# A change to a kernel

A Trainium2 kernel in raw Bass. Each change is traced through the code before it is run; then its result is given, and at the end why.

## The inputs

From the reference program:

~~~python
kernel_name = 'mk_seq_preln_d2_jaxref_r8_2b0eb3'
~~~

The reference program's inputs, by name, type and shape:

~~~text
L0_attn_x: float32 [4, 1024, 128]
L0_attn_ln1_g: float32 [128]
L0_attn_ln1_b: float32 [128]
L0_attn_Wq: float32 [128, 1024]
L0_attn_bq: float32 [1024]
L0_attn_Wk: float32 [128, 1024]
L0_attn_bk: float32 [1024]
L0_attn_Wv: float32 [128, 1024]
L0_attn_bv: float32 [1024]
L0_attn_Wg: float32 [128, 1024]
L0_attn_bg: float32 [1024]
L0_attn_decay_logit: float32 [16]
L0_attn_Wo: float32 [1024, 128]
L0_attn_bo: float32 [128]
L0_attn_ln2_g: float32 [128]
L0_attn_ln2_b: float32 [128]
L0_attn_W1: float32 [128, 512]
L0_attn_b1: float32 [512]
L0_attn_W2: float32 [512, 128]
L0_attn_b2: float32 [128]
L0_ffn_Wg: float32 [128, 16]
L0_ffn_bg: float32 [16]
L0_ffn_bias: float32 [16]
L0_ffn_W1: float32 [16, 128, 256]
L0_ffn_b1: float32 [16, 256]
L0_ffn_W2: float32 [16, 256, 128]
L0_ffn_b2: float32 [16, 128]
L1_attn_Wq: float32 [128, 128]
L1_attn_bq: float32 [128]
L1_attn_Wk: float32 [128, 128]
L1_attn_bk: float32 [128]
L1_attn_Wv: float32 [128, 128]
L1_attn_bv: float32 [128]
L1_attn_Wo: float32 [128, 128]
L1_attn_bo: float32 [128]
L1_ffn_Wq: float32 [128, 128]
L1_ffn_bq: float32 [128]
L1_ffn_Wk: float32 [128, 128]
L1_ffn_bk: float32 [128]
L1_ffn_Wv: float32 [128, 128]
L1_ffn_bv: float32 [128]
L1_ffn_Wo: float32 [128, 128]
L1_ffn_bo: float32 [128]
L1_ffn_Wg: float32 [128, 8]
L1_ffn_bg: float32 [8]
L1_ffn_W1: float32 [8, 128, 512]
L1_ffn_b1: float32 [8, 512]
L1_ffn_W2: float32 [8, 512, 128]
L1_ffn_b2: float32 [8, 128]
L1_ffn_g1: float32 [128]
L1_ffn_be1: float32 [128]
L1_ffn_g2: float32 [128]
L1_ffn_be2: float32 [128]
~~~

## The kernel

This version passes the check below. Parts that the changes do not touch are left out, as marked.

~~~python
import numpy as np
import concourse.bass as bass
from concourse import mybir
from contextlib import ExitStack, contextmanager
F32 = mybir.dt.float32
F32R = mybir.dt.float32r
U32 = mybir.dt.uint32
ALU = mybir.AluOpType
ACT = mybir.ActivationFunctionType
AX = mybir.AxisListType
B, L, D = 4, 1024, 128
P = 128
NT = L // P
HALF = 512
NH = L // HALF
TPH = HALF // P
CH = 16 * 64 // P
FF = 512 // P
HEADS, DH = 16, 8
GH = 4
NG = HEADS // GH
GR = GH * DH
# ... lines 23 to 29 stand in the diff
COLS, at = {}, 0
for name, n in (("ln1_g", 1), ("ln1_b", 1), ("bq", CH), ("bk", CH), ("bv", CH), ("bg", CH), ("decay", CH),
                ("ln2_g", 1), ("ln2_b", 1), ("b1", FF),
                ("att0_bq", 1), ("att0_bk", 1), ("att0_bqr", 1), ("att0_bkr", 1),
                ("att1_bq", 1), ("att1_bk", 1), ("att1_bqr", 1), ("att1_bkr", 1)):
    COLS[name] = (at, at + n)
    at += n
NCOLS = at
ROWS = {name: i for i, name in enumerate(("bo", "b2", "att0_bv", "att0_bo", "att1_bv", "att1_bo",
                                          "g1", "be1", "g2", "be2"))}
GATES = {name: i for i, name in enumerate(("moe0_bg", "moe0_bias", "moe1_bg"))}
FIRST_LOADS = 12
INV = 8
# ... lines 43 to 51 left out
def stage(nc, *names):
    with ExitStack() as ctx:
        sems = [ctx.enter_context(nc.semaphore(n)) for n in names]
# ... lines 55 to 57 left out
        first = 0
        for n in range(1, len(numbers) + 1):
            if n == len(numbers) or numbers[n] != numbers[n - 1] + 1:
                nc.gpsimd.sem_clear(range(numbers[first], numbers[n - 1] + 1))
                first = n
        nc.all_engine_barrier()
def chain(eng, sem):
    done = [0]
    def link(ins):
        done[0] += 1
        ins.then_inc(sem, 1)
        eng.wait_ge(sem, done[0])
    return link
NORM = ("step", "var_ready", "std_ready", "tile_ready", "turned", "y_copied")
def norm_vector(dve, t, sems, src, dst, twice=None, row_gain=None, row_shift=None):
    step, var_ready, std_ready, tile_ready = sems[:4]
    link = chain(dve, step)
    ways = 1 if twice is None else 2
    var, std, rstd, tmp = (t[k][:, 0:ways, :] for k in ("var", "std", "rstd", "tmp"))
    for i in range(NT):
        last = dve.bn_stats(t["stats"][:, i, :], src[:, i, :])
    link(last)
    for i in range(NT):
        last = dve.bn_aggr(t["mv"][:, i, :], t["stats"][:, i, :])
    link(last)
    last = dve.tensor_scalar(t["var"][:, 0, :], t["mv"][:, :, 1], EPS, None, ALU.add)
    if twice is not None:
        last = dve.tensor_scalar(t["var"][:, 1, :], t["mv"][:, :, 1], 1 + EPS, EPS * EPS, ALU.mult, ALU.add)
# ... lines 86 to 92 left out
    for way, to in ((1, twice), (0, dst)):
        if to is None:
            continue
        for i in range(NT):
            last = dve.tensor_scalar(to[:, i, :], src[:, i, :], t["mv"][:, i, 0:1], t["rstd"][:, way, i:i + 1],
# ... lines 98 to 104 left out
def norm_scalar_root(act, t, sems, ways=1):
    act.wait_ge(sems[1], 1)
    act.activation(t["std"][:, 0:ways, :], t["var"][:, 0:ways, :], ACT.Sqrt).then_inc(sems[2], 1)
def norm_scalar_copy(act, t, sems, dst_t, gain=None, shift=None, bank0=0):
    turned, y_copied = sems[4:6]
    for h in range(NH):
        act.wait_ge(turned, TPH * (h + 1))
        out, bank = dst_t[:, h * HALF:(h + 1) * HALF], t["psum"][:, bank0 + h, :]
        if gain is None:
            act.activation(out, bank, ACT.Copy).then_inc(y_copied, 1)
        else:
            act.activation(out, bank, ACT.Identity, scale=gain, bias=shift).then_inc(y_copied, 1)
def norm_tensor(pe, t, sems, dst, bank0=0):
    for i in range(NT):
        pe.wait_ge(sems[3], i + 1)
        pe.transpose(t["psum"][:, bank0 + i // TPH, (i % TPH) * P:(i % TPH + 1) * P], dst[:, i, :],
                     t["ident"][:, :]).then_inc(sems[4], 1)
def split_inputs(act, t, sems, high):
    for h in range(NH):
        act.wait_ge(sems[5], h + 1)
        s = slice(h * HALF, (h + 1) * HALF)
        act.activation(t["y_high"][:, s], t["y_f"][:, s], ACT.Copy).then_inc(high, 1)
def take_low_inputs(dve, t, high):
    for h in range(NH):
# ... lines 129 to 134 stand in the diff
        def _(sp):
            sp.wait_ge(t["first_loaded"], 16 * (FIRST_LOADS - 4))
        @block.vector
        def _(dve):
            norm_vector(dve, t, sems, t["x"](), t["xn"], twice=t["yn"])
            for i in range(4):
                dve.wait_ge(w_high, i + 1)
                dve.tensor_tensor(w.low[:, i, :], t["ffh"][:, i, :], w.high[:, i, :].bitcast(F32),
                                  ALU.subtract)
            take_low_inputs(dve, t, high)
        @block.scalar
        def _(act):
            norm_scalar_root(act, t, sems, 2)
            act.wait_ge(t["weights_loaded"], 16 * 4)
            for i in range(4):
                act.activation(w.high[:, i, :], t["ffh"][:, i, :], ACT.Copy).then_inc(w_high, 1)
            norm_scalar_copy(act, t, sems, t["y_f"], t["col"]("ln1_g"), t["col"]("ln1_b"))
            split_inputs(act, t, sems, high)
        @block.tensor
        def _(pe):
            norm_tensor(pe, t, sems, t["yn"])
def recurrence(nc, t, w):
    units = [(c, h) for c in range(CH) for h in range(NH)]
    NB, LAG, BANKS = 3, 2, 6
    psum, col = t["psum"], t["col"]
    with stage(nc, *NORM, "proj_done", "act_used", "dve_used", "scanned", "gated", "out_done", "x_added", "x_summed") as \
            (block, *sems, proj_done, act_used, dve_used, scanned, gated, out_done, x_added, x_summed):
        @block.tensor
        def _(pe):
            def project(u):
                c, h = units[u]
                for i, m in enumerate((2, 1, 3, 0)):
# ... lines 167 to 170 left out
                    for k, (a, y) in enumerate(((w.high, "y_high"), (w.high, "y_low"), (w.low, "y_high"))):
                        last = pe.matmul(psum[:, n % BANKS, :], a[:, m, c * P:(c + 1) * P],
                                         t[y][:, h * HALF:(h + 1) * HALF], start=(k == 0), stop=(k == 2))
                    last.then_inc(proj_done, 1)
            def output(u):
                c, h = units[u]
                pe.wait_ge(gated, u + 1)
                for i in range(TPH):
                    last = pe.matmul(psum[:, BANKS + h, i * P:(i + 1) * P], t["gated"][:, u % NB, i * P:(i + 1) * P],
# ... lines 180 to 187 left out
            norm_tensor(pe, t, sems, t["xn"])
# ... lines 189 to 202 left out
            norm_scalar_copy(act, t, sems, t["y_t"], col("ln2_g"), col("ln2_b"))
# ... lines 204 to 226 left out
                dve.scalar_tensor_tensor(t["x2"][:, s, :], psum[:, BANKS + h, :].rearrange("p (a d) -> p a d", d=D),
                                         64 ** -0.5, t["x2"][:, s, :], ALU.mult, ALU.add).then_inc(x_summed, 1)
            dve.wait_ge(x_summed, NH)
            norm_vector(dve, t, sems, t["x2"], t["xn"])
        @block.gpsimd
        def _(pool):
            pool.tensor_tensor(t["x2"][:, :, :], t["xn"][:, :, :], t["row"]("bo"), ALU.add).then_inc(x_added, 1)
            for u in range(len(units)):
                pool.wait_ge(scanned, u + 1)
                pool.wait_ge(dve_used, 2 * u + 2)
                if u >= NB:
                    pool.wait_ge(out_done, u - NB + 1)
                pool.tensor_tensor(t["gated"][:, u % NB, :], t["state"][:, u % 2, :], t["qg"][:, u % 2, :],
                                   ALU.mult).then_inc(gated, 1)
def feed_forward(nc, t, w):
    psum, col = t["psum"], t["col"]
# ... lines 243 to 271 left out
        def _(pool):
            link = chain(pool, x_step)
            link(pool.tensor_tensor(t["x"](), t["x"](), t["x2"][:, :, :], ALU.add))
            link(pool.tensor_tensor(t["x"](), t["x"](), t["row"]("b2"), ALU.add))
# ... lines 276 to 286 left out
    lg, mx, ix, sel, wt, tmp = (t[k] for k in ("lg", "mx8", "ix8", "sel", "wt", "tmp2"))
# ... lines 288 to 296 left out
        last = dve.max(mx[:, i, :], lg[:, i, :])
    link(last)
    for i in range(B * NT):
        last = dve.max_index(ix[:, i, :], mx[:, i, :], lg[:, i, :])
# ... lines 301 to 313 left out
    psum, T, TE = t["psum"], B * NT, B * NT * E
    lg, sel, oh0, oh1, both, pos, cnt, upto = (t[k] for k in ("lg", "sel", "oh0", "oh1", "both", "pos", "cnt", "upto"))
    per, end, base = t["per"], t["end"], t["base"]
# ... lines 317 to 321 left out
        def _(act):
            act.wait_ge(to_exp, 1)
            if layer:
                act.activation(lg[:, :, :], lg[:, :, :], ACT.Exp).then_inc(exped, 1)
            else:
                act.activation(t["tmp2"][:, :, 1], t["tmp2"][:, :, 0], ACT.Exp).then_inc(exped, 1)
        @block.tensor
        def _(pe):
            pe.wait_ge(both_ready, 1)
            both_flat = both[:, :, :].rearrange("p t e -> p (t e)")
            pe.matmul(psum[:, 0, 0:TE], t["before"][:, :], both_flat, start=True, stop=True)
            pe.matmul(psum[:, 1, 0:TE], t["ones"][:, :], both_flat, start=True, stop=True).then_inc(counted, 1)
# ... lines 334 to 371 left out
    psum, T = t["psum"], B * NT
    sel, hi, lo, G = t["sel"], t["hi"], t["lo"], INV
# ... lines 374 to 396 left out
        def _(pe):
            for n in range(pairs):
                if n % G == 0:
                    pe.wait_ge(lo_ready, n // G + 1)
                pe.wait_ge(hi_ready, n + 1)
                last = pe.matmul(psum[:, 2, 0:tiles], t["lo_hot"][:, (n // G) % 2, n % G, :],
                                 t["hi_hot"][:, n % (2 * G), 0:tiles], start=(n == 0), stop=(n == pairs - 1))
                last.then_inc(used, 1)
def expert_tiles(nc, t, tiles, F, func):
    psum, W1, W2, B1 = t["psum"], 0, F * P, 2 * F * P
    B2 = B1 + F
    NX, NST = PLACES, 3
    with stage(nc, "staged", "turned", "x_ready", "hidden", "activated", "y_done", "y_ready",
# ... lines 410 to 415 left out
        def _(pool):
            for i in range(tiles):
                if i >= NX:
                    pool.wait_ge(turned, i - NX + 1)
                pool.indirect_dma_start(t["x_in"][:, i % NX, :], None, t["n_rows"],
                                        bass.IndirectOffsetOnAxis(ap=t["token_of"][:, i:i + 1], axis=0))\
                    .then_inc(gathered[i % NX], 16)
        @block.sync
        def _(sp):
            for i in range(tiles):
                sp.wait_ge(y_ready, i + 1)
                sp.dma_start(t["answers"][i * P:(i + 1) * P, :], t["y_out"][:, i % NX, :]).then_inc(stored[i % NX], 16)
            for i in range(tiles - NX, tiles):
                sp.wait_ge(stored[i % NX], 16 * (i // NX + 1))
        @block.tensor
        def _(pe):
            def turn(i):
                pe.wait_ge(gathered[i % NX], gathers[i % NX] + 16 * (i // NX + 1))
                if i >= 2:
                    pe.wait_ge(x_ready, i - 1)
                pe.transpose(psum[:, i % 2, 0:P], t["x_in"][:, i % NX, :], t["ident"][:, :]).then_inc(turned, 1)
# ... lines 437 to 463 left out
        def _(act):
            for i in range(tiles):
                act.wait_ge(hidden, i + 1)
                if i >= 2:
                    act.wait_ge(y_done, i - 1)
                for f in range(F):
                    act.activation(t["hid"][:, i % 2, f, :], psum[:, 2 + i % 2, f * P:(f + 1) * P], func,
                                   bias=t["stage"][:, i % NST, B1 + f:B1 + f + 1]).then_inc(activated, 1)
# ... lines 472 to 488 left out
                dve.tensor_copy(t["stage"][:, i % NST, :], t["ew"][:, bass.ds(e, 1), :]
                                .rearrange("p a c -> p (a c)")).then_inc(staged, 1)
# ... lines 491 to 493 left out
                    x_copy(i)
                if i >= 2:
                    y_copy(i - 2)
                if i + 1 < tiles:
                    stage_weights(i + 1)
def fetch(pool, t, b):
    for i in range(NT):
        for k in range(2):
            pool.indirect_dma_start(t["back"][:, b % 2, i, k, :], None, t["answers"],
# ... lines 503 to 519 stand in the diff
        def _(sp):
            sp.wait_ge(sems[3], NT)
            sp.dma_start(t["n_rows"][bass.ds(b * L, L), :].rearrange("(i p) d -> p i d", p=P),
                         t["xn"][:, :, :]).then_inc(stored, 16)
            sp.wait_ge(stored, 16)
        if layer == 1:
            @block.gpsimd
            def _(pool):
                pool.wait_ge(sems[3], NT)
                pool.tensor_copy(t["n_view"](), t["xn"][:, :, :])
        @block.scalar
        def _(act):
            norm_scalar_root(act, t, sems)
            norm_scalar_copy(act, t, sems, t["y_t"])
        @block.tensor
        def _(pe):
            norm_tensor(pe, t, sems, t["xn"])
            for i in range(NT):
                pe.wait_ge(sems[5], i // TPH + 1)
                last = pe.matmul(t["psum"][:, 2, i * E:(i + 1) * E], t["y_t"][:, i * P:(i + 1) * P],
                                 w.gate[layer][:, 0:E], start=True, stop=True)
            last.then_inc(done, 1)
        @block.vector
        def _(dve):
            norm_vector(dve, t, sems, src, t["xn"], row_gain=row_gain, row_shift=row_shift)
            v = t["lg"][:, bass.ds(b * NT, NT), :]
            dve.wait_ge(done, 1)
            dve.tensor_tensor(v, t["psum"][:, 2, 0:NT * E].rearrange("p (t e) -> p t e", e=E),
                              t["grow"](f"moe{layer}_bg", E), ALU.add).then_inc(logit_step, 1)
            if layer == 0:
                dve.wait_ge(logit_step, 1)
# ... lines 551 to 557 stand in the diff
                sp.wait_ge(added, h + 1)
                sp.dma_start(t["out_v"][b, :, h * TPH:(h + 1) * TPH, :], x(h * TPH, TPH))\
                    .then_inc(t["out_stored"], 16)
        @block.gpsimd
        def _(pool):
            if b + 1 < B:
                fetch(pool, t, b + 1)
                pool.wait_ge(t["fetched"], t["fetches"])
        @block.scalar
        def _(act):
# ... lines 568 to 670 stand in the diff
S_BANK, NS = 0, 3
M_BANK, NM = 3, 4
O_BANK = 7
STEPS = NH * NT
LEAD = 24
QUARTER = HALF // 2
UH = UN // NH
WARM = 8
GROUPS = B * NG
def fill_plan():
    plan = [[] for _ in range(GROUPS * STEPS + 8)]
    first = [("max", *divmod(u, UN), k) for u in range(LEAD) for k in range(2)]
# ... lines 683 to 686 left out
    for g in range(GROUPS):
# ... lines 688 to 692 left out
        if g % NG == NG - 1:
            s = STEPS * (g + 1)
            plan[s + 3] += [("turn_o", g // NG, h, 0) for h in range(NH)]
            plan[s + 5] += [("project", g // NG, h, 0) for h in range(NH)]
    return first, plan
def attention(nc, t, w, layer, a):
    psum = t["psum"]
    first, plan = fill_plan()
    fills = first + [f for at in plan for f in at]
    number = {f: n for n, f in enumerate(fills)}
    by_act = [f[0] == "turn_o" for f in fills]
    nsteps = GROUPS * STEPS
    heads = ((2, 0), (3, 1))
    units = [j for _ in range(NT) for step in range(2) for j in heads[step]]
# ... lines 707 to 724 stand in the diff
                    sp.dma_start(a["ks"][r, n, j % KM, :].bitcast(F32), t["parts"][b, 1, h0 + j, :, :])\
                        .then_inc(loaded[n], 16)
            def store_maxima(g, h):
                sp.wait_ge(turned, NH * g + h + 1)
                r = ROWS_QK - 1
                sp.dma_start(a["qs"][r:P:GR, g % NKF, h * HALF:(h + 1) * HALF].bitcast(F32)
                             .rearrange("r (i c) -> r i c", c=P), a["m_row"][:, h, :].bitcast(F32)).then_inc(row[h], 16)
# ... lines 732 to 739 left out
        def _(pe):
# ... lines 741 to 749 left out
            def fill(f):
                kind, g, u, k = f
# ... lines 752 to 766 left out
                elif kind == "turn_out":
                    pe.wait_ge(out_copied, NH * g + u + 1)
                    for i in range(TPH):
                        last = pe.transpose(psum[:, bank, i * P:(i + 1) * P], a["o_raw"][:, u, i * P:(i + 1) * P],
# ... lines 771 to 795 left out
            def weigh(s, part):
# ... lines 797 to 803 left out
                for j in range(GH):
                    last = pe.matmul(psum[GR * j:GR * j + VW, O_BANK, q],
# ... lines 806 to 839 left out
        def _(act):
            def copy_out(g, h):
                act.wait_ge(weighed, STEPS * g + NT * (h + 1))
                if g:
                    act.wait_ge(filled, number["turn_out", g - 1, h, 0] + 1)
                act.activation(a["o_raw"][:, h, :], psum[:, O_BANK, :], ACT.Copy).then_inc(out_copied, 1)
            def copy_o(b):
                for h in range(NH):
                    act.wait_ge(filled, number["turn_o", b, h, 0] + 1)
# ... lines 849 to 855 stand in the diff
                    if j == 0 and s >= NP // GH:
                        act.wait_ge(weighed, s - NP // GH + 1)
                    act.wait_ge(scored, n + 1)
                    act.activation(a["p"][:, n % NP, :], psum[:, S_BANK + n % NS, :], ACT.Exp, scale=DH ** -0.5)\
                        .then_inc(exped, 1)
                    if j == 2 and s and s % NT == 0:
                        copy_out((s - 1) // STEPS, (s - 1) % STEPS // NT)
                if s % (NG * STEPS) == 3 and s > STEPS:
                    copy_o(s // (NG * STEPS) - 1)
            copy_out(GROUPS - 1, NH - 1)
            copy_o(B - 1)
        @block.vector
        def _(dve):
            recips = 0
            for n, (kind, g, u, k) in enumerate(fills):
# ... lines 871 to 874 left out
                if kind == "max":
                    i, j = place(u)
                    c = UH * (i // TPH) + TPH * j + i % TPH
                    dve.tensor_reduce(a["mh"][:, g % 2, c, k:k + 1], psum[:, bank, :], AX.X, ALU.max).then_inc(used, 1)
                    if (u % UH, k) == (UH - 1, 1):
                        h = u // UH
                        dve.wait_ge(used, n + 1 - sum(by_act[:n + 1]))
                        dve.tensor_reduce(a["mx"][:, g % 2, UH * h:UH * (h + 1)], a["mh"][:, g % 2, UH * h:UH * (h + 1), :],
                                          AX.X, ALU.max).then_inc(merged, 1)
                elif kind == "turn_max":
                    if g:
                        dve.wait_ge(row[u], 16 * g)
                    dve.tensor_copy(a["m_row"][:, u, :], psum[0:UH, bank, 0:P]).then_inc(turned, 1)
                    dve.wait_ge(turned, NH * g + u + 1)
                    dve.sem_inc(used, 1)
                elif kind == "turn_out":
                    out = psum[:, bank, :].rearrange("p (i j c) -> p i j c", i=TPH, j=GH)
                    recips += 1
                    dve.reciprocal(a["rs"][:, recips % 2, :, :], out[:, :, :, DH]).then_inc(recip, 1)
                    dve.wait_ge(recip, recips)
                    o = a["o"][:, u * TPH:(u + 1) * TPH, (g % NG) * GR:(g % NG + 1) * GR]\
                        .rearrange("p i (j c) -> p i j c", c=DH)
                    dve.tensor_tensor(o, out[:, :, :, 0:DH],
# ... lines 898 to 903 stand in the diff
    pass
def build(nc, x_in, cols_in, rows_in, gates_in, ident_in, cos_in, sin_in, w0_in, wo_in, w1_in, w2_in,
          att_in, gate_in, consts_in, moe0_in, moe1_in, out):
    with ExitStack() as ctx:
        names = {}
        def sb(name, shape, dt=F32, where=ctx):
            names[name] = names.get(name, 0) + 1
            return where.enter_context(nc.sbuf_tensor(f"{name}_{names[name]}", shape, dt))
        t = {}
        t["psum"] = ctx.enter_context(nc.psum_tensor("psum", [P, 8, HALF], F32))
        for name in ("xn", "x2"):
            t[name] = sb(name, [P, NT, D])
        x_all, n_all = sb("x_all", [P, B * NT, D]), sb("n_all", [P, B * NT, D])
        t["y_t"] = sb("y_t", [P, L])
        cols, rows, gates = sb("cols", [P, NCOLS]), sb("rows", [P, len(ROWS), D]), sb("gates", [P, len(GATES), 16])
        t["rows"] = rows
        t["ident"] = sb("ident", [P, P])
        t["parts"] = nc.dram_tensor("qk_parts", [B, 2, HEADS, ROWS_QK, L], F32).ap()
        t["moe_loaded"] = ctx.enter_context(nc.semaphore("moe_loaded"))
        t["weights_loaded"] = ctx.enter_context(nc.semaphore("weights_loaded"))
        t["first_loaded"] = ctx.enter_context(nc.semaphore("first_loaded"))
        t["decay"] = sb("decay", [P, CH])
        t["stats"], t["mv"] = sb("stats", [P, NT, 6]), sb("mv", [P, NT, 2])
        for name in ("var", "std", "rstd", "tmp"):
            t[name] = sb(name, [P, 2, NT])
        t["col"] = lambda name, i=0: cols[:, COLS[name][0] + i:COLS[name][0] + i + 1]
        t["row"] = lambda name: rows[:, ROWS[name]:ROWS[name] + 1, :].to_broadcast([P, NT, D])
        t["grow"] = lambda name, E: gates[:, GATES[name]:GATES[name] + 1, 0:E].to_broadcast([P, NT, E])
        w = Weights()
        att = sb("att", [P, 2, 6, P])
# ... lines 934 to 944 stand in the diff
        def view(tiles, b):
            return lambda i=0, n=NT: tiles[:, bass.ds(b * NT + i, n), :]
        x_v = x_in.rearrange("b (i p) d -> p (b i) d", p=P)
        with stage(nc, "loaded") as (block, loaded):
            @block.sync
            def _(sp):
                for to, of in ((x_all[:, 0:NT, :], x_v[:, 0:NT, :]), (cols[:, :], cols_in), (t["ident"][:, :], ident_in)):
                    sp.dma_start(to, of).then_inc(loaded, 16)
                sp.wait_ge(loaded, 48)
            @block.scalar
            def _(act):
                act.wait_ge(loaded, 48)
                lo, hi = COLS["decay"]
                act.activation(t["decay"][:, :], cols[:, lo:hi], ACT.Sigmoid)
# ... lines 959 to 988 left out
        def mixture(layer, E, F, func, tiles, prepare):
            W, T = 2 * F * P + F + D, B * NT
            with ExitStack() as scope:
# ... lines 992 to 1005 left out
                t["stage"] = sb("stage", [P, 3, W], where=scope)
                t["hi"], t["lo"] = sb("hi", [P, T, 2], where=scope), sb("lo", [P, T, 2], where=scope)
# ... lines 1008 to 1017 left out
                for eng in (nc.vector, nc.tensor, nc.gpsimd):
                    eng.wait_ge(t["moe_loaded"], 32 * (layer + 1))
                route(nc, t, layer, E, tiles)
                invert(nc, t, tiles)
                expert_tiles(nc, t, tiles, F, func)
        def fetch_first(scope):
            t["back"] = sb("back", [P, 2, NT, 2, D], where=scope)
            t["mixed"] = sb("mixed", [P, NT, D], where=scope)
            with stage(nc) as (block,):
                @block.gpsimd
                def _(pool):
                    fetch(pool, t, 0)
# ... lines 1030 to 1083 stand in the diff
                lambda b: gate_logits(nc, t, w, 1, b, 8, t["n_view"](), t["row"]("g1"), t["row"]("be1")))
        experts.close()
        with ExitStack() as scope:
            fetch_first(scope)
            for b in range(B):
                t["x"], t["n_view"] = view(x_all, b), view(n_all, b)
                finish(nc, t, b)
            nc.sync.wait_ge(t["out_stored"], 16 * NH * B)
def layout(i):
# ... lines 1093 to 1111 left out
    rows = {"bo": "L0_attn_bo", "b2": "L0_attn_b2", "att0_bv": "L1_attn_bv", "att0_bo": "L1_attn_bo",
            "att1_bv": "L1_ffn_bv", "att1_bo": "L1_ffn_bo", "g1": "L1_ffn_g1", "be1": "L1_ffn_be1",
            "g2": "L1_ffn_g2", "be2": "L1_ffn_be2"}
    row = np.stack([i[rows[n]] for n in ROWS])
# ... lines 1116 to 1120 left out
    att = []
    for wq, wk, wv, wo in ((i["L1_attn_Wq"].T, i["L1_attn_Wk"].T, i["L1_attn_Wv"].T, i["L1_attn_Wo"].T),
                           (i["L1_ffn_Wq"], i["L1_ffn_Wk"], i["L1_ffn_Wv"], i["L1_ffn_Wo"])):
# ... lines 1124 to 1158 left out
~~~

## The check

Each version is built for the chip and then run in the instruction-level simulator with its race detector on. The run must end, and the outputs must be finite and agree with the reference within bounds. A version can fail by a data race, a semaphore race, a deadlock, NaN or inf, wrong values, a read of memory that it has not written, or a refusal by the build. The simulator fills memory that was never written with NaN and refuses most reads of bytes that still belong to an earlier tile.

## Change 1, to the kernel above

~~~diff
--- before.py
+++ after.py
@@ -23,7 +23,7 @@
 VE = DH + 1
 VW = 32
 ROWS_QK = 3 * DH + 1
-PART_STORES = 6
+PAIRS = 3
 KT = 64
 KM = KT // GR
 EPS = 1e-5
@@ -129,6 +129,25 @@
         dve.wait_ge(high, h + 1)
         s = slice(h * HALF, (h + 1) * HALF)
         dve.tensor_tensor(t["y_low"][:, s], t["y_f"][:, s], t["y_high"][:, s].bitcast(F32), ALU.subtract)
+def norm_steps(dve, t, link, sems, nth, src, dst):
+    var_ready, std_ready, tile_ready = sems
+    var, std, rstd, tmp = (t[k][:, 0:1, :] for k in ("var", "std", "rstd", "tmp"))
+    for i in range(NT):
+        last = dve.bn_stats(t["stats"][:, i, :], src[:, i, :])
+    link(last)
+    for i in range(NT):
+        last = dve.bn_aggr(t["mv"][:, i, :], t["stats"][:, i, :])
+    link(last)
+    dve.tensor_scalar(t["var"][:, 0, :], t["mv"][:, :, 1], EPS, None, ALU.add).then_inc(var_ready, 1)
+    dve.wait_ge(std_ready, nth + 1)
+    link(dve.reciprocal(rstd, std))
+    link(dve.tensor_tensor(tmp, rstd, rstd, ALU.mult))
+    link(dve.tensor_tensor(tmp, tmp, var, ALU.mult))
+    link(dve.tensor_scalar(tmp, tmp, -0.5, 1.5, ALU.mult, ALU.add))
+    link(dve.tensor_tensor(rstd, rstd, tmp, ALU.mult))
+    for i in range(NT):
+        dve.tensor_scalar(dst[:, i, :], src[:, i, :], t["mv"][:, i, 0:1], t["rstd"][:, 0, i:i + 1],
+                          ALU.subtract, ALU.mult).then_inc(tile_ready, 1)
 def recurrence_start(nc, t, w):
     with stage(nc, *NORM, "high", "w_high") as (block, *sems, high, w_high):
         @block.sync
@@ -503,17 +522,15 @@
                                     bass.IndirectOffsetOnAxis(ap=t["slot_of"][:, b * NT + i, k:k + 1], axis=0))\
                 .then_inc(t["fetched"], 16)
             t["fetches"] += 16
-def combine(dve, t, b, copied, mixed, out, base):
-    dve.tensor_copy(t["w_now"][:, :, :], t["wt"][:, bass.ds(b * NT, NT), :]).then_inc(copied, 1)
-    dve.wait_ge(copied, 1)
+def combine(dve, t, b, mixed, out, base, done=0):
     for i in range(NT):
-        dve.scalar_tensor_tensor(t["mixed"][:, i, :], t["back"][:, b % 2, i, 0, :], t["w_now"][:, i, 0:1],
+        dve.scalar_tensor_tensor(t["mixed"][:, i, :], t["back"][:, b % 2, i, 0, :], t["wt"][:, b * NT + i, 0:1],
                                  base(i, 1).rearrange("p a d -> p (a d)"), ALU.mult, ALU.add).then_inc(mixed, 1)
     for i in range(NT):
-        dve.wait_ge(mixed, i + 1)
+        dve.wait_ge(mixed, done + i + 1)
         dve.scalar_tensor_tensor(out(i, 1).rearrange("p a d -> p (a d)"), t["back"][:, b % 2, i, 1, :],
-                                 t["w_now"][:, i, 1:2], t["mixed"][:, i, :], ALU.mult, ALU.add).then_inc(mixed, 1)
-    dve.wait_ge(mixed, 2 * NT)
+                                 t["wt"][:, b * NT + i, 1:2], t["mixed"][:, i, :], ALU.mult, ALU.add).then_inc(mixed, 1)
+    dve.wait_ge(mixed, done + 2 * NT)
 def gate_logits(nc, t, w, layer, b, E, src, row_gain=None, row_shift=None):
     with stage(nc, *NORM, "done", "logit_step", "stored") as (block, *sems, done, logit_step, stored):
         @block.sync
@@ -551,7 +568,7 @@
                 dve.tensor_tensor(v, v, t["grow"]("moe0_bias", E), ALU.add)
 def finish(nc, t, b):
     xn, x2, x = t["xn"], t["x2"], t["x"]
-    with stage(nc, *NORM, "copied", "mixed", "added") as (block, *sems, copied, mixed, added):
+    with stage(nc, *NORM, "mixed", "added") as (block, *sems, mixed, added):
         @block.sync
         def _(sp):
             for h in range(NH):
@@ -568,103 +585,163 @@
             norm_scalar_root(act, t, sems)
         @block.vector
         def _(dve):
-            combine(dve, t, b, copied, mixed, lambda i, n: xn[:, i:i + n, :], t["n_view"])
+            combine(dve, t, b, mixed, lambda i, n: xn[:, i:i + n, :], t["n_view"])
             norm_vector(dve, t, sems, xn, x2, row_gain=t["row"]("g2"), row_shift=t["row"]("be2"))
             dve.wait_ge(sems[3], NT)
             for h in range(NH):
                 dve.tensor_tensor(x(h * TPH, TPH), x(h * TPH, TPH), x2[:, h * TPH:(h + 1) * TPH, :],
                                   ALU.add).then_inc(added, 1)
-def attention_inputs(nc, t, w, layer, a, b):
+def wait_for_pair(eng, t, layer, pair):
+    uses = len(range(pair % PAIRS, 2 * B, PAIRS))
+    eng.wait_ge(t["pair_stored"][pair % PAIRS], 48 * (layer * uses + pair // PAIRS + 1))
+def attention_inputs(nc, t, w, layer, a):
     psum, col = t["psum"], t["col"]
     wq, wk, wqr, wkr, wv, wo = w.att[layer]
-    jobs = [(k, h) for k in range(2) for h in range(NH)]
-    with stage(nc, *NORM, "proj_done", "rot_used", "summed", "high", "low", "v_done", "rot_a", "copied", "mixed") as \
-            (block, *sems, proj_done, rot_used, summed, high, low, v_done, rot_a, copied, mixed):
-        stored, before = t["parts_stored"], PART_STORES * 16 * (B * layer + b)
+    jobs = [(b, k, h) for b in range(B) for k in range(2) for h in range(NH)]
+    JB = 2 * NH
+    T_BANK, V_BANK = 6, 4
+    with stage(nc, "loaded", "row_set", "rows_stored", "mixed", "step", "var_ready", "std_ready", "tile_ready", "turned",
+               "y_copied", "proj_done", "rot_a", "rot_used", "summed", "high", "low", "v_done", "v_used") as \
+            (block, loaded, row_set, rows_stored, mixed, step, var_ready, std_ready, tile_ready, turned,
+             y_copied, proj_done, rot_a, rot_used, summed, high, low, v_done, v_used):
         @block.sync
         def _(sp):
-            for k, (first, second, third) in enumerate((("qh", "qh", "ql"), ("kh", "kl", "kh"))):
-                for i, part in enumerate((first, second, third)):
-                    sp.wait_ge(low if part in ("ql", "kl") else high, NH * (k + 1))
-                    sp.dma_start(t["parts"][b, k, :, i * DH:(i + 1) * DH, :],
-                                 a[part][:, :].bitcast(F32)).then_inc(stored, 16)
+            sp.dma_start(t["cos"][:, :], a["cos_in"]).then_inc(loaded, 16)
+            sp.dma_start(t["sin"][:, :], a["sin_in"]).then_inc(loaded, 16)
+            if layer == 0:
+                sp.wait_ge(row_set, 2)
+                for b in range(B):
+                    for k, name in enumerate(("ra", "rb")):
+                        sp.dma_start(t["parts"][b, k, :, ROWS_QK - 1, :].rearrange("h (a c) -> h a c", a=2),
+                                     a[name][0:HEADS, :, :]).then_inc(rows_stored, 16)
+            for b in range(B):
+                for k in range(2):
+                    pair = 2 * b + k
+                    for i, kind in enumerate((("hi", "hi", "lo"), ("hi", "lo", "hi"))[k]):
+                        sp.wait_ge(high if kind == "hi" else low, NH * (pair + 1))
+                        sp.dma_start(t["parts"][b, k, :, i * DH:(i + 1) * DH, :],
+                                     a[kind][:, pair % PAIRS, :].bitcast(F32)).then_inc(t["pair_stored"][pair % PAIRS], 16)
         @block.tensor
         def _(pe):
-            norm_tensor(pe, t, sems, t["xn"], 6)
-            for n, (k, h) in enumerate(jobs):
-                if n >= 2:
-                    pe.wait_ge(rot_used, n - 1)
-                pe.wait_ge(sems[5], h + 1)
-                for i, m in enumerate(((wq, wqr), (wk, wkr))[k]):
-                    pe.matmul(psum[:, 2 * (n % 2) + i, :], m, t["y_t"][:, h * HALF:(h + 1) * HALF],
-                              start=True, stop=True).then_inc(proj_done, 1)
-            for i in range(NT):
-                last = pe.matmul(psum[:, 4 + i // TPH, (i % TPH) * P:(i % TPH + 1) * P], t["y_t"][:, i * P:(i + 1) * P],
-                                 wv, start=True, stop=True)
-                if i % TPH == TPH - 1:
-                    last.then_inc(v_done, 1)
+            def turn(b):
+                for i in range(NT):
+                    if b and i % TPH == 0:
+                        pe.wait_ge(y_copied, NH * (b - 1) + i // TPH + 1)
+                    pe.wait_ge(tile_ready, NT * b + i + 1)
+                    pe.transpose(psum[:, T_BANK + i // TPH, (i % TPH) * P:(i % TPH + 1) * P], a["norm"][b](i, 1)
+                                 .rearrange("p a d -> p (a d)"), t["ident"][:, :]).then_inc(turned, 1)
+            def project(b):
+                y = a["y"][b % 2]
+                for n in range(JB * b, JB * (b + 1)):
+                    _, k, h = jobs[n]
+                    if n >= 2:
+                        pe.wait_ge(rot_used, n - 1)
+                    pe.wait_ge(y_copied, NH * b + h + 1)
+                    for i, m in enumerate(((wq, wqr), (wk, wkr))[k]):
+                        pe.matmul(psum[:, 2 * (n % 2) + i, :], m, y[:, h * HALF:(h + 1) * HALF],
+                                  start=True, stop=True).then_inc(proj_done, 1)
+                for i in range(NT):
+                    h = i // TPH
+                    if b and i % TPH == 0:
+                        pe.wait_ge(v_used, NH * (b - 1) + h + 1)
+                    last = pe.matmul(psum[:, V_BANK + h, (i % TPH) * P:(i % TPH + 1) * P], y[:, i * P:(i + 1) * P],
+                                     wv, start=True, stop=True)
+                    if i % TPH == TPH - 1:
+                        last.then_inc(v_done, 1)
+            for b in range(B):
+                turn(b)
+                project(b)
         @block.vector
         def _(dve):
+            link = chain(dve, step)
+            def norm(b):
+                if layer == 0:
+                    dve.wait_ge(t["fetched"], t["fetches"] + 16 * 2 * NT * (b + 1))
+                    combine(dve, t, b, mixed, a["x"][b], a["x"][b], 2 * NT * b)
+                norm_steps(dve, t, link, (var_ready, std_ready, tile_ready), b, a["x"][b](), a["norm"][b]())
+            def rotate(b):
+                for n in range(JB * b, JB * (b + 1)):
+                    _, k, h = jobs[n]
+                    s = slice(h * HALF, (h + 1) * HALF)
+                    name = "qk"[k]
+                    dve.wait_ge(proj_done, 2 * n + 1)
+                    if n >= 2:
+                        dve.wait_ge(summed, n - 1)
+                        dve.wait_ge(low, n - 1)
+                    dve.scalar_tensor_tensor(a["ra"][:, n % 2, :], psum[:, 2 * (n % 2), :], col(f"att{layer}_b{name}"),
+                                             t["cos"][:, s], ALU.add, ALU.mult).then_inc(rot_a, 1)
+                    dve.wait_ge(proj_done, 2 * n + 2)
+                    dve.scalar_tensor_tensor(a["rb"][:, n % 2, :], psum[:, 2 * (n % 2) + 1, :],
+                                             col(f"att{layer}_b{name}r"), t["sin"][:, s],
+                                             ALU.add, ALU.mult).then_inc(rot_used, 1)
+                    dve.wait_ge(rot_a, n + 1)
+                    dve.wait_ge(rot_used, n + 1)
+                    dve.tensor_tensor(a["rot"][:, n % 2, :], a["ra"][:, n % 2, :], a["rb"][:, n % 2, :],
+                                      ALU.add).then_inc(summed, 1)
+                bias = t["rows"][:, ROWS[f"att{layer}_bv"]:ROWS[f"att{layer}_bv"] + 1, :].to_broadcast([P, TPH, D])
+                for h in range(NH):
+                    dve.wait_ge(v_done, NH * b + h + 1)
+                    dve.tensor_tensor(t["v_ext"][:, b * NT + h * TPH:b * NT + (h + 1) * TPH, 0:HEADS * VE]
+                                      .rearrange("p i (h c) -> p i h c", c=VE)[:, :, :, 0:DH],
+                                      psum[:, V_BANK + h, :].rearrange("p (i h d) -> p i h d", i=TPH, d=DH),
+                                      bias.rearrange("p i (h d) -> p i h d", d=DH), ALU.add).then_inc(v_used, 1)
             if layer == 0:
-                combine(dve, t, b, copied, mixed, t["x"], t["x"])
-            norm_vector(dve, t, sems, t["x"](), t["xn"])
-            for n, (k, h) in enumerate(jobs):
-                s = slice(h * HALF, (h + 1) * HALF)
-                name = "qk"[k]
-                dve.wait_ge(proj_done, 2 * n + 1)
-                if n >= 2:
-                    dve.wait_ge(summed, n - 1)
-                    dve.wait_ge(low, n - 1)
-                dve.scalar_tensor_tensor(a["ra"][:, n % 2, :], psum[:, 2 * (n % 2), :], col(f"att{layer}_b{name}"),
-                                         t["cos"][:, s], ALU.add, ALU.mult).then_inc(rot_a, 1)
-                dve.wait_ge(proj_done, 2 * n + 2)
-                dve.scalar_tensor_tensor(a["rb"][:, n % 2, :], psum[:, 2 * (n % 2) + 1, :],
-                                         col(f"att{layer}_b{name}r"), t["sin"][:, s],
-                                         ALU.add, ALU.mult).then_inc(rot_used, 1)
-                dve.wait_ge(rot_a, n + 1)
-                dve.wait_ge(rot_used, n + 1)
-                dve.tensor_tensor(a["rot"][:, n % 2, :], a["ra"][:, n % 2, :], a["rb"][:, n % 2, :],
-                                  ALU.add).then_inc(summed, 1)
-            for h in range(NH):
-                dve.wait_ge(v_done, h + 1)
-                bias = t["rows"][:, ROWS[f"att{layer}_bv"]:ROWS[f"att{layer}_bv"] + 1, :].to_broadcast([P, TPH, D])
-                dve.tensor_tensor(t["v_ext"][:, b * NT + h * TPH:b * NT + (h + 1) * TPH, 0:HEADS * VE]
-                                  .rearrange("p i (h c) -> p i h c", c=VE)[:, :, :, 0:DH],
-                                  psum[:, 4 + h, :].rearrange("p (i h d) -> p i h d", i=TPH, d=DH),
-                                  bias.rearrange("p i (h d) -> p i h d", d=DH), ALU.add)
+                dve.memset(a["ra"][0:HEADS, :, :], 0.0).then_inc(row_set, 1)
+                dve.memset(a["rb"][0:HEADS, :, :], -1.0).then_inc(row_set, 1)
+                dve.memset(t["v_ext"][:, :, :], 1.0)
+                dve.memset(a["qs"][:, :, :].bitcast(F32), 0.0)
+                dve.memset(a["ks"][:, :, :, :].bitcast(F32), 0.0)
+            norm(0)
+            dve.wait_ge(loaded, 32)
+            if layer == 0:
+                dve.wait_ge(rows_stored, 16 * 2 * B)
+            for b in range(B):
+                if b + 1 < B:
+                    norm(b + 1)
+                rotate(b)
         @block.gpsimd
         def _(pool):
-            def take_low(n):
-                k, h = jobs[n]
-                s = slice(h * HALF, (h + 1) * HALF)
-                hi, lo = ((a["qh"], a["ql"]), (a["kh"], a["kl"]))[k]
-                pool.wait_ge(high, n + 1)
-                if before:
-                    pool.wait_ge(stored, before)
-                pool.tensor_tensor(lo[:, s], a["rot"][:, n % 2, :], hi[:, s].bitcast(F32),
-                                  ALU.subtract).then_inc(low, 1)
-            if layer == 0 and b + 1 < B:
-                fetch(pool, t, b + 1)
-            if b == B - 1:
-                pool.memset(a["qs"][:, :, :].bitcast(F32), 0.0)
-                pool.memset(a["ks"][:, :, :, :].bitcast(F32), 0.0)
-            pool.wait_ge(sems[3], NT)
-            pool.tensor_tensor(t["sum"](), (t["x"]() if layer == 0 else t["xn"][:, :, :]),
-                               t["row"](f"att{layer}_bo"), ALU.add)
-            for n in range(len(jobs)):
-                take_low(n)
-            if layer == 0 and b + 1 < B:
-                pool.wait_ge(t["fetched"], t["fetches"])
+            def take_low(b):
+                for n in range(JB * b, JB * (b + 1)):
+                    _, k, h = jobs[n]
+                    s = slice(h * HALF, (h + 1) * HALF)
+                    pair = 2 * b + k
+                    pool.wait_ge(high, n + 1)
+                    pool.tensor_tensor(a["lo"][:, pair % PAIRS, s], a["rot"][:, n % 2, :],
+                                       a["hi"][:, pair % PAIRS, s].bitcast(F32), ALU.subtract).then_inc(low, 1)
+            if layer == 0:
+                for b in range(2):
+                    fetch(pool, t, b)
+            for b in range(B):
+                if layer == 0 and b + 2 < B:
+                    pool.wait_ge(mixed, 2 * NT * (b + 1))
+                    fetch(pool, t, b + 2)
+                take_low(b)
         @block.scalar
         def _(act):
-            norm_scalar_root(act, t, sems)
-            norm_scalar_copy(act, t, sems, t["y_t"], bank0=6)
-            for n, (k, h) in enumerate(jobs):
-                s = slice(h * HALF, (h + 1) * HALF)
-                act.wait_ge(summed, n + 1)
-                if before:
-                    act.wait_ge(stored, before)
-                act.activation((a["qh"], a["kh"])[k][:, s], a["rot"][:, n % 2, :], ACT.Copy).then_inc(high, 1)
+            def copy_turned(b):
+                act.wait_ge(var_ready, b + 1)
+                act.activation(t["std"][:, 0:1, :], t["var"][:, 0:1, :], ACT.Sqrt).then_inc(std_ready, 1)
+                if b >= 2:
+                    act.wait_ge(v_done, NH * (b - 1))
+                for h in range(NH):
+                    act.wait_ge(turned, NT * b + TPH * (h + 1))
+                    act.activation(a["y"][b % 2][:, h * HALF:(h + 1) * HALF], psum[:, T_BANK + h, :], ACT.Copy)\
+                        .then_inc(y_copied, 1)
+            def take_high(b):
+                for n in range(JB * b, JB * (b + 1)):
+                    _, k, h = jobs[n]
+                    pair = 2 * b + k
+                    act.wait_ge(summed, n + 1)
+                    if pair >= PAIRS:
+                        wait_for_pair(act, t, layer, pair - PAIRS)
+                    act.activation(a["hi"][:, pair % PAIRS, h * HALF:(h + 1) * HALF], a["rot"][:, n % 2, :], ACT.Copy)\
+                        .then_inc(high, 1)
+            copy_turned(0)
+            for b in range(B):
+                if b + 1 < B:
+                    copy_turned(b + 1)
+                take_high(b)
 UN = GH * NT
 NKF = 4
 NP = 3 * GH
@@ -707,18 +784,24 @@
     def place(u):
         return u // GH, units[u]
     with stage(nc, "loaded0", "loaded1", "loaded2", "loaded3", "row0", "row1", "filled", "used", "turned",
-               "merged", "scored", "exped", "weighed", "out_copied", "recip", "o_copied") as \
+               "merged", "summed", "scored", "exped", "weighed", "out_copied", "recip", "o_copied") as \
             (block, loaded0, loaded1, loaded2, loaded3, row0, row1, filled, used, turned,
-             merged, scored, exped, weighed, out_copied, recip, o_copied):
+             merged, summed, scored, exped, weighed, out_copied, recip, o_copied):
         loaded, row = (loaded0, loaded1, loaded2, loaded3), (row0, row1)
+        @block.gpsimd
+        def _(pool):
+            for b in range(B):
+                v = a["sum"][b]()
+                pool.tensor_tensor(v, v, t["row"](f"att{layer}_bo"), ALU.add).then_inc(summed, 1)
         @block.sync
         def _(sp):
             def load(g):
                 if g >= NKF:
                     sp.wait_ge(scored, GH * STEPS * (g - NKF + 1))
                 b, h0, n = g // NG, (g % NG) * GH, g % NKF
-                if b == B - 1:
-                    sp.wait_ge(t["parts_stored"], PART_STORES * 16 * B * (layer + 1))
+                if g % NG == 0:
+                    for k in range(2):
+                        wait_for_pair(sp, t, layer, 2 * b + k)
                 for j in range(GH):
                     r = slice(GR * j, GR * j + ROWS_QK)
                     sp.dma_start(a["qs"][r, n, :].bitcast(F32), t["parts"][b, 0, h0 + j, :, :]).then_inc(loaded[n], 16)
@@ -849,7 +932,8 @@
                     bank = M_BANK + number["turn_o", b, h, 0] % NM
                     act.activation(t["y_t"][:, h * HALF:(h + 1) * HALF], psum[:, bank, :], ACT.Copy)\
                         .then_inc(o_copied, 1)
-            act.wait_ge(t["parts_stored"], PART_STORES * 16 * B * (layer + 1))
+            for pair in range(2 * B - PAIRS, 2 * B):
+                wait_for_pair(act, t, layer, pair)
             for s in range(nsteps):
                 for j in range(GH):
                     n = GH * s + j
@@ -898,6 +982,7 @@
                                       a["rs"][:, recips % 2, :, :].unsqueeze(3).to_broadcast([P, TPH, GH, DH]),
                                       ALU.mult).then_inc(used, 1)
                 else:
+                    dve.wait_ge(summed, g + 1)
                     v = a["sum"][g](u * TPH, TPH)
                     dve.tensor_tensor(v, psum[:, bank, :].rearrange("p (a d) -> p a d", d=D), v, ALU.add).then_inc(used, 1)
 class Weights:
@@ -934,11 +1019,12 @@
         w.att = [[att[:, i, k, :] for k in range(6)] for i in range(2)]
         gate_w = sb("gate_w", [P, 2, 16])
         w.gate = [gate_w[:, i, :] for i in range(2)]
-        t["wt"], t["w_now"] = sb("wt", [P, B * NT, 2]), sb("w_now", [P, NT, 2])
+        t["wt"] = sb("wt", [P, B * NT, 2])
         t["n_rows"] = nc.dram_tensor("n_rows", [B * L, D], F32).ap()
         t["answers"] = nc.dram_tensor("answers", [SLOT_TILES * P, D], F32).ap()
         t["slot_of"] = sb("slot_of", [P, B * NT, 2], U32)
-        t["parts_stored"], t["out_stored"] = (ctx.enter_context(nc.semaphore(n)) for n in ("parts_stored", "out_stored"))
+        t["out_stored"] = ctx.enter_context(nc.semaphore("out_stored"))
+        t["pair_stored"] = [ctx.enter_context(nc.semaphore(f"pair_stored{i}")) for i in range(PAIRS)]
         t["gathered"] = [ctx.enter_context(nc.semaphore(f"gathered{i}")) for i in range(PLACES)]
         t["gathers"] = [0] * PLACES
         t["fetched"], t["fetches"] = ctx.enter_context(nc.semaphore("fetched")), 0
@@ -1030,54 +1116,34 @@
                     pool.wait_ge(t["fetched"], t["fetches"])
         mixture(0, 16, 2, ACT.Relu, 80, lambda b: gate_logits(nc, t, w, 0, b, 16, t["x"]()))
         experts.close()
-        for layer in range(2):
-            with ExitStack() as scope:
-                a = {}
-                t["v_ext"] = sb("v_ext", [P, B * NT, HEADS * VE + VW - VE], where=scope)
-                a["qs"] = sb("qs", [P, NKF, L], F32R, where=scope)
-                a["ks"] = sb("ks", [P, NKF, KM, L], F32R, where=scope)
-                a["mx"] = sb("mx", [P, 2, UN], where=scope)
-                a["mh"] = sb("mh", [P, 2, UN, 2], where=scope)
-                a["m_row"] = sb("m_row", [UH, NH, P], F32R, where=scope)
-                a["rs"] = sb("rs", [P, 2, TPH, GH], where=scope)
-                target = (x_all, n_all)[layer]
+        with ExitStack() as both:
+            a = {"cos_in": cos_in, "sin_in": sin_in}
+            t["v_ext"] = sb("v_ext", [P, B * NT, HEADS * VE + VW - VE], where=both)
+            a["qs"] = sb("qs", [P, NKF, L], F32R, where=both)
+            a["ks"] = sb("ks", [P, NKF, KM, L], F32R, where=both)
+            a["mx"] = sb("mx", [P, 2, UN], where=both)
+            a["mh"] = sb("mh", [P, 2, UN, 2], where=both)
+            a["m_row"] = sb("m_row", [UH, NH, P], F32R, where=both)
+            a["rs"] = sb("rs", [P, 2, TPH, GH], where=both)
+            a["x"], a["norm"] = [view(x_all, b) for b in range(B)], [view(n_all, b) for b in range(B)]
+            a["o"] = t["x2"]
+            for layer in range(2):
+                a["sum"] = (a["x"], a["norm"])[layer]
                 with ExitStack() as inner:
                     t["cos"], t["sin"] = sb("cos", [P, L], where=inner), sb("sin", [P, L], where=inner)
-                    for name in ("qh", "ql", "kh", "kl"):
-                        a[name] = sb(name, [P, L], F32R, where=inner)
+                    for name in ("hi", "lo"):
+                        a[name] = sb(name, [P, PAIRS, L], F32R, where=inner)
                     for name in ("ra", "rb", "rot"):
                         a[name] = sb(name, [P, 2, HALF], where=inner)
-                    with stage(nc, "loaded", "row_set", "rows_stored") as (block, loaded, row_set, rows_stored):
-                        @block.sync
-                        def _(sp):
-                            sp.dma_start(t["cos"][:, :], cos_in).then_inc(loaded, 16)
-                            sp.dma_start(t["sin"][:, :], sin_in).then_inc(loaded, 16)
-                            if layer == 0:
-                                sp.wait_ge(row_set, 2)
-                                for b in range(B):
-                                    for k, name in enumerate(("ra", "rb")):
-                                        sp.dma_start(t["parts"][b, k, :, ROWS_QK - 1, :].rearrange("h (a c) -> h a c", a=2),
-                                                     a[name][0:HEADS, :, :]).then_inc(rows_stored, 16)
-                                sp.wait_ge(rows_stored, 16 * 2 * B)
-                            sp.wait_ge(loaded, 32)
-                        if layer == 0:
-                            @block.vector
-                            def _(dve):
-                                dve.memset(a["ra"][0:HEADS, :, :], 0.0).then_inc(row_set, 1)
-                                dve.memset(a["rb"][0:HEADS, :, :], -1.0).then_inc(row_set, 1)
-                        @block.gpsimd
-                        def _(pool):
-                            pool.memset(t["v_ext"][:, :, :], 1.0)
+                    a["y"] = (t["y_t"], sb("y_b", [P, L], where=inner))
                     if layer == 0:
-                        fetch_first(inner)
-                    for b in range(B):
-                        t["x"], t["sum"] = view(x_all, b), view(target, b)
-                        attention_inputs(nc, t, w, layer, a, b)
-                a["p"] = sb("p", [P, NP, HALF], where=scope)
-                a["o_raw"] = sb("o_raw", [P, NH, HALF], where=scope)
-                a["o"] = t["x2"]
-                a["sum"] = [view(target, b) for b in range(B)]
-                attention(nc, t, w, layer, a)
+                        t["back"] = sb("back", [P, 2, NT, 2, D], where=inner)
+                        t["mixed"] = t["x2"]
+                    attention_inputs(nc, t, w, layer, a)
+                with ExitStack() as scope:
+                    a["p"] = sb("p", [P, NP, HALF], where=scope)
+                    a["o_raw"] = sb("o_raw", [P, NH, HALF], where=scope)
+                    attention(nc, t, w, layer, a)
         room_for_experts(8, 4)
         load_experts(1)
         mixture(1, 8, 4, ACT.Gelu, 72,
~~~

### Trace

1. The diff, in order.
- Constants: `PART_STORES` goes, `PAIRS = 3` comes.
- `norm_steps`: a norm driven by cumulative counts; touches `stats`, `mv`, `var`, `std`, `rstd`, `tmp`.
- `combine`: reads `wt` directly instead of `w_now`, with an offset `done` on `mixed`; `finish` follows suit.
- `attention_inputs`: one stage for all four batches. PSUM banks 0-3 (projections), 4-5 (v), 6-7 (turns); `hi`, `lo` with three slots; `y` with two; `back` with two; memsets move to Vector.
- `fetch` for batches 0 and 1 is issued at once on the Pool queue; waits for it move to Vector.
- `attention`: the bias add moves to Pool with `summed`; `parts_stored` becomes three `pair_stored` semaphores.
- `build`: one scope for both layers; `mixed` aliases `x2`; `w_now` goes and `y_b` comes.

2. `combine`. For b = 1, `done` = 16: the first loop brings `mixed` to 24, and the second waits for 17 to 24, each matching the write of its own tile i in order on Vector. The closing wait is 32. `wt` is the whole table that the old copy read. For the in-place use, `out` and `base` are the same view, and the second loop writes x tile i only after the first loop's tile i has completed. This closes.

3. `norm_steps`. `var_ready` reaches b+1, ScalarE waits `var_ready, b + 1` and gives `std_ready` b+1. Vector waits `nth + 1`, so `var` is not rewritten while ScalarE reads it. Every later arithmetic step goes through `link`, whose count continues across batches because one chain is made. The final writes to `norm` are counted by `tile_ready`, 8 per batch; PE waits `NT * b + i + 1`. The counts agree.

4. Can the interleaving deadlock? ScalarE runs `copy_turned(1)` before `take_high(0)`. That needs PE `turn(1)`, hence `project(0)`, whose jobs 2 and 3 wait `rot_used` 1 and 2. Vector jobs 0 and 1 have no `low` wait, so both are given after `norm(1)`, whose root ScalarE gives before waiting on `turned`. The v matmuls of batch 0 wait for nothing more. Then `take_high(0)` starts, `low` follows, and Vector jobs 2 and 3 proceed. Middle trip: `project(1)` jobs 4 to 7 need `rot_used` 3 to 6; Vector jobs 4 and 5 need `low` 3 and 4, from batch 0. `norm(2)` comes before them and needs only the root from `copy_turned(2)`, reached after `take_high(0)`. Batch 3 has the same shape. No cycle appears.

5. PSUM and `y`. A projection bank pair is reused after `rot_used, n - 1`, which follows its reader. `turn(b)` waits `y_copied` of b-1 per half. Bank 4+h waits `v_used` of b-1. Overwriting `y[b % 2]` at b = 2 waits `v_done` 2, both halves of batch 0, and PE matmuls complete in order as the Trainium skill's TensorE page states. Closed.

6. `hi` and `lo`. Pairs 0,3,6 use slot 0; 1,4,7 slot 1; 2,5 slot 2. Uses per layer are 3,3,2. Pair 3 waits 48 on slot 0, pair 6 waits 96, and layer 1's pair 0 waits for 192. The next pair's three stores start only after `high` of that pair, hence after the previous 48 have all arrived, so no foreign increment can fill a wait. `lo` is written after `high, n + 1`, which carries the ScalarE wait. ScalarE's final waits cover pairs 5, 6 and 7 before `p` is written over the freed tiles.

7. The gathers. `fetch` issues 8 x 2 = 16 indirect DMAs, each with `.then_inc(t["fetched"], 16)`: 256 per batch on one semaphore. Pool now does `for b in range(2): fetch(pool, t, b)`, with no wait between in the code: 32 DMAs, 512 increments. Vector's first wait is `dve.wait_ge(t["fetched"], t["fetches"] + 16 * 2 * NT * (b + 1))`. The vector block stands before the gpsimd block, so the base is most plainly its value before these fetches, and b = 0 waits for base + 256 out of base + 512.

8. Does 256 mean that batch 0 landed? The Trainium skill's DMA page says each DMA's 16 engines post +1 independently, nothing orders DMAs across the engines, and two DMAs in flight sharing one semaphore let a later DMA's early completions fill the count of an earlier one. Example: one engine finishes 17 gathers, fourteen finish 16 and one has finished only 15; the count is 256 and the last gather of batch 0 lacks a share. `combine` would then read `back[:, 0]` incomplete.

9. Does another line order them? Pool waits on `mixed` only before `fetch(2)`, long after. `mixed` comes from the very combine in question. The removed code waited `pool.wait_ge(t["fetched"], t["fetches"])` for the whole total at a stage's end, and issued one batch at a time before the next total; that separation is gone. Later trips are alike: `fetch(2)` is issued after combine 0 while `fetch(1)` may be in flight, so 512 can be met from 768. Only the last, 1024, covers everything issued. Elsewhere the code splits such semaphores per slot (`gathered[i % NX]`, `loaded[n]`, `pair_stored`).

10. Remaining places. `rows_stored` 128 and `loaded` 32 are waited as totals. In `attention`, `project` carries the batch as g, so `summed, g + 1` is 1 to 4 and Pool gives four. The `qs`, `ks` and `v_ext` memsets now precede any load; PAD rows stay zero in layer 1, where only rows 0-24 of each group are reloaded. `x2` as `mixed` ends before `attention` writes `o`. Space: `hi`/`lo` grow 8 KiB, `y_b` adds 4, and `mixed` saves 4; the total cannot be formed with lines left out, and growth is small.

11. Forecast. Values, slots and progress hold up. The weak place is step 7: a partial wait on a semaphore with two batches of gathers in flight, which different increments can meet. A race detector should report the wait at `norm(0)`; the unordered read of `back` is the same fault, named second.

Verdict before the run: it fails with a semaphore race (chance of passing: 12 in 100).

### Result

The version failed with a semaphore race.

~~~text
SemaphoreRace: DVE (I-5732) waits for semaphore $115 fetched >= 256, which can be met by Pool (I-6149) (incremented it to 16), Pool (I-6152) (incremented it to 32), Pool (I-6155) (incremented it to 48), Pool (I-6158) (incremented it to 64), Pool (I-6161) (incremented it to 80), Pool (I-6164) (incremented it to 96), Pool (I-6167) (incremented it to 112), Pool (I-6170) (incremented it to 128), Pool (I-6173) (incremented it to 144), Pool (I-6176) (incremented it to 160), Pool (I-6179) (incremented it to 176), Pool (I-6182) (incremented it to 192), Pool (I-6185) (incremented it to 208), Pool (I-6188) (incremented it to 224), Pool (I-6191) (incremented it to 240), Pool (I-6194) (incremented it to 256) and also by Pool (I-6149) (incremented it to 16), Pool (I-6152) (incremented it to 32), Pool (I-6155) (incremented it to 48), Pool (I-6158) (incremented it to 64), Pool (I-6161) (incremented it 
~~~

## Trying a fix

Steps 7 to 9 found this fault. DVE (I-5732) is `norm(0)`'s wait for `fetched >= 256`. Pool (I-6149) to (I-6194) are the 16 gathers listed as one way to meet it; the second way is cut off. A repair can give the two batches in flight separate counts.

~~~diff
--- before.py
+++ after.py
@@ -516,11 +516,12 @@
                 if i + 1 < tiles:
                     stage_weights(i + 1)
-def fetch(pool, t, b):
+def fetch(pool, t, b, sem=None):
     for i in range(NT):
         for k in range(2):
             pool.indirect_dma_start(t["back"][:, b % 2, i, k, :], None, t["answers"],
                                     bass.IndirectOffsetOnAxis(ap=t["slot_of"][:, b * NT + i, k:k + 1], axis=0))\
-                .then_inc(t["fetched"], 16)
-            t["fetches"] += 16
+                .then_inc(t["fetched"] if sem is None else sem, 16)
+            if sem is None:
+                t["fetches"] += 16
 def combine(dve, t, b, mixed, out, base, done=0):
     for i in range(NT):
@@ -602,7 +603,10 @@
     T_BANK, V_BANK = 6, 4
     with stage(nc, "loaded", "row_set", "rows_stored", "mixed", "step", "var_ready", "std_ready", "tile_ready", "turned",
-               "y_copied", "proj_done", "rot_a", "rot_used", "summed", "high", "low", "v_done", "v_used") as \
+               "y_copied", "proj_done", "rot_a", "rot_used", "summed", "high", "low", "v_done", "v_used",
+               "fetched0", "fetched1") as \
             (block, loaded, row_set, rows_stored, mixed, step, var_ready, std_ready, tile_ready, turned,
-             y_copied, proj_done, rot_a, rot_used, summed, high, low, v_done, v_used):
+             y_copied, proj_done, rot_a, rot_used, summed, high, low, v_done, v_used,
+             fetched0, fetched1):
+        fetched = (fetched0, fetched1)
         @block.sync
         def _(sp):
@@ -657,5 +661,5 @@
             def norm(b):
                 if layer == 0:
-                    dve.wait_ge(t["fetched"], t["fetches"] + 16 * 2 * NT * (b + 1))
+                    dve.wait_ge(fetched[b % 2], 16 * 2 * NT * (b // 2 + 1))
                     combine(dve, t, b, mixed, a["x"][b], a["x"][b], 2 * NT * b)
                 norm_steps(dve, t, link, (var_ready, std_ready, tile_ready), b, a["x"][b](), a["norm"][b]())
@@ -712,9 +716,9 @@
             if layer == 0:
                 for b in range(2):
-                    fetch(pool, t, b)
+                    fetch(pool, t, b, fetched[b])
             for b in range(B):
                 if layer == 0 and b + 2 < B:
                     pool.wait_ge(mixed, 2 * NT * (b + 1))
-                    fetch(pool, t, b + 2)
+                    fetch(pool, t, b + 2, fetched[b % 2])
                 take_low(b)
         @block.scalar
~~~

Each slot of `back` now has its own count. Batch b + 2 is issued only after `mixed` shows that combine b has finished, hence after Vector's wait for 256 on that semaphore; the wait for 512 counts everything issued on it. `t["fetches"]` skips these gathers, so the whole-total waits in `fetch_first` and `finish` stay exact. The stage needs two more semaphores and no tile space. A second fault hidden in the large rewrite remains the main risk. Chance of passing: 80 in 100.

The patched version passed the check.

The run confirms that separate counts for even and odd batches end the reported race and that no second fault stops this check; the patched version was not run on a chip. The patch cures the fault and gives up nothing of the change: batches 0 and 1 may still be in flight together. It costs two semaphores, which layer 1 also allocates but does not use. The printed code shows no other place to mend.

## Why change 1 failed

The rule is from the Trainium skill's DMA page: the engines of a DMA finish independently, so where DMAs in flight share one semaphore, a later DMA's early completions can fill the count that a wait for the earlier ones expects. Before the change, one batch was issued per stage and `pool.wait_ge(t["fetched"], t["fetches"])` covered everything issued. That page reports stale data on trn2 from such sharing, so a run on the chip could read stale rows of `back`; this was not run on a chip.

The trace in hindsight. The forecast was right; steps 7 and 8 decided it. Four side remarks are inexact, and none touches the verdict. Step 1 says that the bias add moves to Pool, but it was already on Pool in `attention_inputs` and only moves into `attention`. Step 4 says that `norm(2)` needs only the root, but in layer 0 it also waits for the gathers of batch 2, which Pool issues once `mixed` reaches 16. Step 6 says that layer 1's pair 0 waits for 192, but `take_high` waits only from pair 3 on: in layer 1 it is pair 3 that waits for 192, the count that covers pair 0's stores. Step 9 says that Pool waits on `mixed` only before `fetch(2)`, but it also waits before `fetch(3)`. Step 7 took the base from the block order; the message's 256 settles it as 0. The unordered read of `back` that step 11 puts second is the same fault, and the patched version closes it with full totals per slot. The growth in step 10 follows from printed lines, but whether the total fits rested on left-out lines; the patched version, which keeps those tiles, built and passed.

To carry over. When a change lets a second batch of DMAs start before the first has been waited for, check each wait on their shared semaphore: every increment that the wait does not count must be ordered after the wait or after the increments that it counts. Where that does not hold, add that order, wait for the full total, or give each in-flight buffer slot its own semaphore.
